# A change to a kernel

A Trainium2 kernel in raw Bass. Each change is traced through the code before it is run; then its result is given, and at the end why.

## The inputs

From the reference program:

~~~python
kernel_name = 'mk_hybrid_d2_jaxref_r8_0c78fb'
~~~

The reference program's inputs, by name, type and shape:

~~~text
L0_attn_a_x: float32 [4, 512, 128]
L0_attn_a_Wq: float32 [4, 128, 128]
L0_attn_a_Wk: float32 [4, 128, 128]
L0_attn_a_Wv: float32 [4, 128, 128]
L0_attn_a_Wo: float32 [4, 128, 128]
L0_attn_a_bo: float32 [4, 128]
L0_attn_a_ln1_g: float32 [4, 128]
L0_attn_a_ln1_b: float32 [4, 128]
L0_attn_a_W1: float32 [4, 128, 512]
L0_attn_a_b1: float32 [4, 512]
L0_attn_a_W2: float32 [4, 512, 128]
L0_attn_a_b2: float32 [4, 128]
L0_attn_a_ln2_g: float32 [4, 128]
L0_attn_a_ln2_b: float32 [4, 128]
L0_attn_b_w_attn: float32 [128, 384]
L0_attn_b_w_proj: float32 [128, 128]
L0_attn_b_embk: float32 [128, 8]
L0_attn_b_embv: float32 [128, 8]
L0_ffn_Wg: float32 [128, 8]
L0_ffn_bg: float32 [8]
L0_ffn_We: float32 [8, 128, 128]
L0_ffn_be: float32 [8, 128]
L1_attn_a_Wq: float32 [128, 128]
L1_attn_a_bq: float32 [128]
L1_attn_a_Wk: float32 [128, 128]
L1_attn_a_bk: float32 [128]
L1_attn_a_Wv: float32 [128, 128]
L1_attn_a_bv: float32 [128]
L1_attn_a_Wo: float32 [128, 128]
L1_attn_a_bo: float32 [128]
L1_attn_a_rel_k_emb: float32 [257, 8]
L1_attn_a_rel_v_emb: float32 [257, 8]
L1_attn_b_Wq: float32 [128, 128]
L1_attn_b_bq: float32 [128]
L1_attn_b_Wk: float32 [128, 128]
L1_attn_b_bk: float32 [128]
L1_attn_b_Wv: float32 [128, 128]
L1_attn_b_bv: float32 [128]
L1_attn_b_k_kernel: float32 [128, 256]
L1_attn_b_k_D: float32 [128]
L1_attn_b_ssm_kernel: float32 [128, 256]
L1_attn_b_D: float32 [128]
L1_attn_b_Wo: float32 [128, 128]
L1_attn_b_bo: float32 [128]
L1_ffn_wqkv: float32 [2, 128, 1536]
L1_ffn_q_scale: float32 [2, 64]
L1_ffn_k_scale: float32 [2, 64]
L1_ffn_wo: float32 [2, 512, 128]
L1_ffn_ln_g: float32 [2, 128]
L1_ffn_ln_b: float32 [2, 128]
L1_ffn_w1: float32 [2, 128, 682]
L1_ffn_b1: float32 [2, 682]
L1_ffn_w2: float32 [2, 341, 128]
L1_ffn_b2: float32 [2, 128]
~~~

## The kernel

This version passes the check below. Parts that the changes do not touch are left out, as marked.

~~~python
from contextlib import ExitStack
import concourse.bass as bass
from concourse import mybir
F32 = mybir.dt.float32
F32R = mybir.dt.float32r
ALU = mybir.AluOpType
ACT = mybir.ActivationFunctionType
AX = mybir.AxisListType
P = 128
C = 4
T = 512
NT = T // P
BANKS = 8
# ... lines 14 to 18 left out
HEADS_R, D_R, QG = 16, 8, 8
GROUPS = T // QG
TILES = C * GROUPS
CHUNKS = TILES // 4
# ... lines 23 to 29 stand in the diff
EV_LO, EV_W = 2 * P, 3 * P
SEG, NEAR_W = 3 * P + QG, 6 * P + QG
EXPERTS = 8
DEPTH_W, HEADS_W, D_W, WIN = 2, 8, 64, 64
# ... lines 34 to 37 left out
def columns(parts):
    at, out = 0, {}
    for name, width in parts:
        out[name] = (at, width)
        at += width
# ... lines 43 to 52 stand in the diff
WE, WE_W = columns([("experts", EXPERTS * P), ("gate", EXPERTS), ("be", P), ("bg", EXPERTS)])
WR, WR_W = columns([("q", 128), ("k", 128), ("v", 128), ("o", 128), ("bq", 1), ("bk", 1), ("bv", 1), ("bo", 1)])
WW, WW_W = columns([
# ... lines 56 to 63 left out
    def __init__(self, kind, n, k, load, stream, norm, updated, shift, affine, rotations, weighed, c=0, w=0, i=0, half=0, which=0, conv=0,
                 x="", pt=0, hp=0, src="", via="", dst="", gain=None, table=None, name="", u=0, tile=None):
# ... lines 66 to 68 left out
        self.affine, self.rotations, self.weighed = affine, rotations, weighed
        self.c, self.w, self.i = c, w, i
        self.half, self.which, self.conv = half, which, conv
        self.x, self.pt, self.hp = x, pt, hp
        self.src, self.via, self.dst = src, via, dst
# ... lines 74 to 115 left out
    banks, before, newest = [], [], [-1] * BANKS
    state = {"tile": 0, "stream": 0, "load": -1, "pool": range(BANKS)}
    lane_norm, lane_shift, lane_stream = [-1] * C, [-1] * C, [0] * C
    def add(kind, load=None, **more):
# ... lines 120 to 394 left out
        self.which, self.G, self.g = which, G, G % BATCH
        self.at = which * TILES + G
        self.batch = G // BATCH
# ... lines 398 to 405 left out
def hybrid_network(nc, ins, scratch, out):
    plan, released, bank_of, tile_before = make_plan()
    ctx = ExitStack()
    with ctx:
        def sb(name, shape, dtype=F32):
            return ctx.enter_context(nc.sbuf_tensor(name, shape, dtype))
        sems = {}
        def sem(name):
            if name not in sems:
                sems[name] = ctx.enter_context(nc.semaphore(name))
            return sems[name]
        bank = [ctx.enter_context(nc.psum_tensor(f"bank{b}", [P, T], F32)) for b in range(BANKS)]
# ... lines 418 to 423 left out
        shifted = sb("shifted", [P, C, T])
        const = sb("const", [P, CONST_W])
        slots = [sb(f"slot{s}", [P, SLOT]) for s in range(2)]
        with nc.sbuf_tensor("table", [P, 8192], F32) as table:
# ... lines 428 to 431 left out
        exact = sb("exact", [P, EXACT_W], F32R)
# ... lines 433 to 437 left out
        def carve(*shape):
            size = 1
            for s in shape:
                size *= s
            a = place[0][:, cursor[0]:cursor[0] + size]
            cursor[0] += size
            assert cursor[0] <= place[1], cursor[0]
            if len(shape) == 1:
                return a
            names = "abcde"[:len(shape)]
            return a.rearrange(f"p ({' '.join(names)}) -> p {' '.join(names)}",
                               **{n: s for n, s in zip(names[1:], shape[1:])})
# ... lines 450 to 453 left out
        PA = carve(3, LOC, 256)
        TA = carve(2, 2, T)
# ... lines 456 to 460 left out
        CN = carve(2, NB_A, LOC, 2, DH_A)
# ... lines 462 to 470 left out
        GL, GE, GG = carve(16, 8), carve(16, 8), carve(16, 8)
# ... lines 472 to 477 left out
        cursor[0] = 0
        place = [low, LOW]
# ... lines 480 to 486 stand in the diff
        cursor[0], place = 0, [halves, WORK_W - LOW]
        A4, AX4 = carve(2, 2, T), carve(2, 2, T)
        B4 = carve(2, T)
        EK_HI, EK_LO = carve(ET_W), carve(ET_W)
        place = [work, WORK_W]
        key_table = work[:, LOW + 2048:LOW + 2048 + ET_W]
# ... lines 493 to 497 left out
        at = WR_W + 2048 + T
# ... lines 499 to 501 left out
        PR = [PR3[:, 0], PR3[:, 1], PR3[:, 2], slots[1][:, WR_W + 2048:WR_W + 2048 + T]]
# ... lines 503 to 507 left out
        PW = carve(3, 4, 256)
# ... lines 509 to 515 left out
        rotary = table[:, 6144:8192].rearrange("p (a t) -> p a t", a=4)
# ... lines 517 to 524 left out
        inverse_dft = table[:, NT * 2 * DFT:NT * 2 * DFT + 2 * FT * T].rearrange("p (a t) -> p a t", a=2 * FT)
        token_io = squared[:, :, :].rearrange("p c (a f) -> p c a f", a=NT)
        token_out = centered[:, :, :].rearrange("p c (a f) -> p c a f", a=NT)
# ... lines 528 to 533 stand in the diff
            a, w = table_[name]
            s = slots[step.load % 2]
            return s[:, a + lo:a + lo + (w if width is None else width)]
# ... lines 537 to 544 stand in the diff
            return bank[bank_of[k]]
        block = ctx.enter_context(nc.Block())
        def source_ready(eng, s, c):
# ... lines 548 to 553 left out
        def reached(eng, name, count):
            if not isinstance(count, int) or count > 0:
                eng.wait_ge(sem(name), count)
        def score_columns(t):
            return t.nk * P if t.which or t.g < 4 else (t.nk - 1) * P + (t.g + 1) * QG
        def core_steps(which):
            for T_ in range(0, STEPS, 2):
                def st(work_, lag, T_=T_):
                    if 0 <= T_ - lag < TILES:
                        work_(Tile(which, T_ - lag))
                yield T_, st
        def batch_after(T_, lag):
            k, rest = divmod(T_ - lag, BATCH)
            return k if rest == 0 and 0 <= k < BATCHES else None
# ... lines 568 to 572 left out
        def _(sp):
# ... lines 574 to 577 left out
            def tables(s):
                if s.which < 2:
                    w = s.which
                    if w == 1:
                        sp.wait_ge(sem("r_head_copied"), BATCHES)
                        sp.wait_ge(sem("r_key_halves"), 2)
# ... lines 584 to 586 left out
                    if w == 0:
                        sp.dma_start(ET8[0:D_R, first:first + rows], embk).then_inc(sem("embk_loaded"), 16)
                    else:
                        for at in (P - 1, SEG + QG - 1):
                            sp.dma_start(ET8[0:D_R, at:at + rows], embk).then_inc(sem("embk_loaded"), 16)
                    sp.dma_start(padded[0:first, :], bc(embv[0:1, :], [first, D_R])).then_inc(sem("embv_padded"), 16)
                    sp.dma_start(padded[first:first + rows, :], embv).then_inc(sem("embv_padded"), 16)
# ... lines 594 to 597 left out
                    if w == 1:
                        sp.dma_start(VT, bass.AP(padded.tensor, EV_LO * D_R, [[4 * D_R, P], [D_R, 4], [1, D_R]])).then_inc(sem("embv_staged"), 16)
                        sp.dma_start(end_left, bass.AP(padded.tensor, 0, [[0, P], [1, D_R]])).then_inc(sem("embv_staged"), 16)
                        sp.dma_start(end_right, bass.AP(padded.tensor, (2 * T - 2) * D_R, [[0, P], [1, D_R]])).then_inc(sem("embv_staged"), 16)
                        relative = scratch[0]
                        sp.wait_ge(sem("embv_relative"), 2)
# ... lines 604 to 606 left out
                        sp.wait_ge(sem("embk_near"), 1)
                    else:
                        sp.wait_ge(sem("embk_widened"), 3)
                    wide = ET_W if w == 0 else NEAR_W
# ... lines 611 to 619 left out
                    else:
                        sp.wait_ge(sem("embv_relative_kept"), 32)
# ... lines 622 to 626 left out
                else:
                    sp.wait_ge(sem("r_head_copied"), 2 * BATCHES)
                    sp.dma_start(table[:, 6144:8192], ins["rotary"]).then_inc(sem("rotary_loaded"), 16)
                    sp.dma_start(table[:, 0:6144], ins["dft"]).then_inc(sem("dft_loaded"), 16)
            def weights(s):
                if s.load >= 2:
                    sp.wait_ge(sem("stream_done"), stage_ends[s.load - 2])
                src = ins["w" + s.name]
                sp.dma_start(slots[s.load % 2][:, 0:src.shape[1]], src).then_inc(sem(f"slot{s.load % 2}_loaded"), 16)
            def w_rotate(s):
                sp.wait_ge(sem("w_sin"), s.n + 1)
                step = D_W // 2
                for a in range(0, P, step):
                    to = a ^ step
                    sp.dma_start(R2[to:to + step, s.n % 3, :], RS[a:a + step, s.n % 3, :]).then_inc(sem(f"w_swapped{s.n % 3}"), 16)
            def enter(s):
                x = ins["x"][s.c].rearrange("(a p) f -> p a f", p=P)
                sp.dma_start(token_io[:, s.c], x).then_inc(sem(f"x_loaded{s.c}"), 16)
            def leave(s):
                sp.wait_ge(sem("token_out_done"), s.n + 1)
# ... lines 647 to 652 stand in the diff
                if s.kind == "w_rotate" and s.load + 1 in loads and loads[s.load + 1] not in order:
                    order.append(loads[s.load + 1])
                if s.kind in ("weights", "tables", "leave", "w_rotate") and s not in order:
# ... lines 656 to 658 left out
            sp.wait_ge(sem("out_written"), 16 * C)
        @block.tensor
        def _(pe):
# ... lines 662 to 666 left out
            def mm(o, l, r, start=True, stop=True):
                return pe.matmul(o, l, r, start=start, stop=stop)
# ... lines 669 to 680 left out
            def norm_mean(s):
                source_ready(pe, s, s.c)
                mm(take(s.k)[:, :], k_("mean"), streams[s.src][:, s.c, :]).then_inc(tile_full, 1)
            def norm_scale(s):
                pe.wait_ge(sem("norm_squared"), s.n + 1)
                mm(take(s.k)[:, :], k_("mean"), squared[:, s.c, :]).then_inc(tile_full, 1)
# ... lines 687 to 697 left out
            def a_context(s):
# ... lines 699 to 706 left out
                for u in range(1, NB_A):
                    dst = o[0:64, (u - 1) * 65:u * 65]
# ... lines 709 to 771 left out
            def gate(s):
                o = take(s.k)
                for c in range(C):
                    pe.wait_ge(sem("norm_done"), C * s.norm + c + 1)
                    for a in range(NT):
                        dst = o[:, (c * NT + a) * 8:(c * NT + a + 1) * 8]
# ... lines 778 to 808 left out
            def core(s):
# ... lines 810 to 813 left out
                pe.wait_ge(sem("r_constants"), 1)
# ... lines 815 to 821 left out
                def spread(t):
                    if t.g % 4 == 0:
# ... lines 824 to 828 left out
                        rows_ = A4 if s.which == 0 else AX4
                        for half in range(2):
                            to = QG * D_R * (1 - half)
# ... lines 832 to 843 left out
                def scores(t):
# ... lines 845 to 857 left out
                    if s.which == 0:
                        last = mm(o[:, (t.nk - 1) * P:t.nk * P], exact_("causal_query"),
# ... lines 860 to 866 stand in the diff
                        last = pe.transpose(o[:, b * P:(b + 1) * P], PR[t.G % 4][:, b * P:(b + 1) * P], ident)
                    last.then_inc(sem("r_turned"), 1)
                def embedded(t):
                    pe.wait_ge(sem("r_turn_copied"), t.at + 1)
                    if t.G % QUAD == 0:
                        reached(pe, "r_chosen", t.at // QUAD - 1)
# ... lines 873 to 877 left out
                    for j, b in enumerate(blocks):
                        apart, first = b - t.block + 1, (P - QG - QG * t.g) * D_R
                        if b < 0:
                            rows_ = k_("zeros")
                        elif s.which and t.block < 2:
                            rows_ = near_right[apart][:, first:first + QG * D_R]
                        else:
                            rows_ = value_table[:, P * D_R * apart + first:P * D_R * apart + first + QG * D_R]
                        for part in range(2):
                            to = 64 * (j % 2) + 32 * part
                            own = slice(QG // 2 * (1 - part), QG // 2 * (2 - part))
                            by_head = o[to:to + 32].rearrange("p (h q) -> p h q", h=HEADS_R)
                            last = mm(by_head[:, :, own], rows_[:, 32 * part:32 * part + 32],
                                      PT[:, t.slot, max(b, 0), :, t.cols][:, :, own],
# ... lines 892 to 897 stand in the diff
                        return
                    lane, block = divmod(k, NT)
                    nk = NT if s.which else block + 1
                    two = sorted((2 * k % 3, (2 * k + 1) % 3))
                    moving = PT[:, two[0]:two[1] + 1:two[1] - two[0]]
                    steps = [(b, i) for b in range(nk) for i in range(4)]
                    if part == 0:
                        pe.wait_ge(sem("r_values_spread"), 4 * (C * s.which + lane) + 4)
                        reached(pe, "r_head_copied", BATCHES * s.which + k)
                    for b, i in steps[-(-part * len(steps) // QG):-(-(part + 1) * len(steps) // QG)]:
                        for strip in range(4):
                            last = mm(bank[7][32 * strip:32 * strip + 32, 0:P], VS[:, b, strip, i, :], moving[:, :, b, 4 * strip + i, :],
                                      start=((b, i) == steps[0]), stop=((b, i) == steps[-1]))
                        if (b, i) == steps[-1]:
                            last.then_inc(sem("r_values"), 1)
                def fold(T_):
                    for half, lag in enumerate(FOLDS[s.which]):
                        k = batch_after(T_, lag)
                        if k is None:
                            continue
                        pe.wait_ge(sem("r_chosen"), (base + BATCH * k + QG * (half + 1)) // QUAD)
# ... lines 919 to 925 left out
                        else:
                            pe.wait_ge(sem("r_diagonal"), min(CHUNKS * 2, CHUNKS + (T_ - 4) // 4 + 1))
                            reached(pe, "r_position_copied", 4 * folds_before(s.which, T_))
                            for i in range(4):
                                for to in range(C):
                                    last = mm(bank[6][32 * to:32 * to + 32, 0:64], k_("fold")[:, 32 * i:32 * i + 32],
                                              WB[:, half, C * i + to, :], start=(i == 0), stop=(i == 3))
                        last.then_inc(sem("r_folded"), 1)
                for T_, st in core_steps(s.which):
                    st(scores, SCORES)
                    st(scores, SCORES - 1)
# ... lines 937 to 942 stand in the diff
                        values(T_)
                        values(T_ + 1)
                        fold(T_)
                        values(T_ + 2)
                        values(T_ + 3)
                pe.wait_ge(sem("r_head_copied"), BATCHES * (s.which + 1))
                if s.which:
                    pe.wait_ge(sem("r_position_added"), 2 * BATCHES)
            def r_out(s):
                o = take(s.k)[:, :]
                mm(o, wt(s, WR, "o"), centered[:, s.c, :]).then_inc(tile_full, 1)
            def w_rotate(s):
                pe.wait_ge(sem("shift_done"), C * s.shift + s.c + 1)
                mm(take(s.k)[:, :], wt(s, WW, s.x, s.pt * P, P), shifted[:, s.c, :]).then_inc(tile_full, 1)
            def w_length(s):
                pe.wait_ge(sem("w_squared"), s.n + 1)
                mm(take(s.k)[:, :], k_("pair_ones"), SQW[:, s.which, :]).then_inc(tile_full, 1)
            def w_value(s):
                mm(take(s.k)[:, :], shifted[:, s.c, s.i * P:(s.i + 1) * P], wt(s, WW, "v")).then_inc(tile_full, 1)
            def w_scores(s):
                pe.wait_ge(sem("w_scaled"), 8 * (s.n // 8) + 2 * s.hp + 2)
                banks = [take(s.k + a) for a in range(2)]
                for u in range(2):
                    i = s.i + u
                    lo = 0 if i else WIN
                    for a in range(2):
                        rows_ = slice(D_W * a, D_W * a + D_W)
# ... lines 970 to 1076 left out
        def _(act):
# ... lines 1078 to 1080 left out
            def copy(dst, src):
                return act.activation(dst, src, ACT.Identity)
# ... lines 1083 to 1111 left out
            def a_turn(s):
                i = s.i % 2
                src, dst = full(s.k), TA[:, i, 0, :]
                if s.w:
                    copy(dst, src[:, :]).then_inc(sem("a_turned_act"), 1)
# ... lines 1117 to 1119 left out
            def a_heads(s):
                act.wait_ge(sem("a_valued"), (NT - 1) * (s.n + 1))
                copy(AT, tile_of(s.tile.k)[:, :]).then_inc(sem("a_heads"), 1)
# ... lines 1123 to 1131 left out
            def gate_turn(s):
                for c in range(C):
                    copy(GST[0:8, c * T:(c + 1) * T], full(s.k + c)[0:8, :]).then_inc(sem("gate_turned"), 1)
# ... lines 1135 to 1149 left out
            def core(s):
                def turned(t):
                    act.wait_ge(sem("r_turned"), t.at + 1)
                    m = t.G // QG
                    if t.G % QG == 0 and m >= 3:
                        act.wait_ge(sem("r_values"), BATCHES * s.which + (m - 3) // 2 + 1)
                    copy(PT[:, t.slot, 0:t.nk, :, t.cols].rearrange("p b h q -> p b q h"),
                         bank[2 + t.G % 2][:, 0:t.nk * P].rearrange("p (b q h) -> p b q h", b=t.nk, q=QG))\
                        .then_inc(sem("r_turn_copied"), 1)
                def exps(t):
# ... lines 1160 to 1171 stand in the diff
                full(s.k)
                act.activation(SQW[:, s.which, :], tile_of(s.k)[:, :], ACT.Square).then_inc(sem("w_squared"), 1)
            def w_length(s):
# ... lines 1175 to 1181 left out
            def w_value(s):
                copy(VW[:, s.c % 2, s.i, :], full(s.k)[:, :]).then_inc(sem("w_v_copied"), 1)
            def w_exps(s):
                small = small_w[:, s.n % 4]
                for u in range(2):
                    lo = 64 if s.i + u else P
                    for a in range(2):
                        row = PW[:, s.n % 3, 2 * u + a, lo:256]
                        one = 2 * u + a
                        act.wait_ge(sem("w_scored"), 4 * s.n + one + 1)
# ... lines 1192 to 1196 left out
            def w_turn(s):
                copy(*turned_columns(s, 0, full(s.k))).then_inc(sem("w_turned_act"), 1)
            def w_heads(s):
                act.wait_ge(sem("w_valued"), s.n + 1)
                copy(AW[:, s.hp, :], tile_of(s.tile.k)[:, :]).then_inc(sem("w_heads_copied"), 1)
# ... lines 1202 to 1206 left out
            def h_kernels(s):
                act.wait_ge(tile_full, s.k + 1)
                copy(KNT[:, :, 0:TAPS], tile_of(s.k)[:, :].rearrange("p (a t) -> p a t", a=2)).then_inc(sem("h_taps"), 1)
                for v in range(2):
                    for part in range(2):
                        copy(SPEC[:, v, part, :], full(s.k + 1 + 2 * v + part)[:, 0:DFT]).then_inc(sem("h_spectra"), 1)
            def h_project(s):
                act.activation(KH[:, s.c, :], full(s.k)[:, :], ACT.Identity, bias=wt(s, WH, "bk")).then_inc(sem("h_projected"), 1)
                act.activation(VH[:, s.c, :], full(s.k + 1)[:, :], ACT.Identity, bias=wt(s, WH, "bv")).then_inc(sem("h_projected"), 1)
                act.activation(QH[:, s.c, :], full(s.k + 2)[:, :], ACT.Identity, bias=wt(s, WH, "bq")).then_inc(sem("h_projected"), 1)
            def h_turn(s):
                copy(KTH[:, s.n % 2, :, :].rearrange("p a t -> p (a t)"), full(s.k)[:, :]).then_inc(sem("h_turned"), 1)
            def h_forward(s):
                for part in range(2):
                    copy(XH[:, s.n % 2, part, :], full(s.k + part)[:, 0:DFT]).then_inc(sem("h_transformed"), 1)
# ... lines 1222 to 1231 left out
        def _(dve):
            chain = [0]
            def link(instruction):
                chain[0] += 1
                instruction.then_inc(sem("vector_chain"), 1)
                dve.wait_ge(sem("vector_chain"), chain[0])
# ... lines 1238 to 1240 left out
            def tables(s):
                if s.which == 2:
                    return
                if s.which == 0:
                    lo, hi = T - P, T
                    dve.wait_ge(sem("embk_loaded"), 16)
                    dve.tensor_copy(ET8[:, 0:lo], bc(ET8[:, lo:lo + 1], [D_R, lo])).then_inc(sem("embk_widened"), 1)
# ... lines 1248 to 1250 left out
                    link(dve.tensor_tensor(ET8[:, lo:2 * T - 1], ET8[:, lo:2 * T - 1], bc(ET8[:, 0:1], [D_R, 2 * T - 1 - lo]), ALU.subtract))
                    dve.memset(ET8[:, 0:lo], 0.0).then_inc(sem("embk_widened"), 1)
                    return
                dve.wait_ge(sem("embv_staged"), 48)
                row = [P, 4, D_R]
# ... lines 1256 to 1262 stand in the diff
                right, left = P - 1, SEG + QG - 1
                fills = ((right + rows, SEG, right + rows - 1), (SEG, left, left), (0, right, left), (left + rows, NEAR_W + QG - 1, left + rows - 1))
                for lo, hi, one in fills:
                    link(dve.tensor_copy(ET8[:, lo:hi], bc(ET8[:, one:one + 1], [D_R, hi - lo])))
                for lo, hi, one in ((0, right + rows, right + rows), (left, NEAR_W + QG - 1, SEG)):
                    link(dve.tensor_tensor(ET8[:, lo:hi], ET8[:, lo:hi], bc(ET8[:, one:one + 1], [D_R, hi - lo]), ALU.subtract))
# ... lines 1269 to 1274 left out
            def add_residual(s, k, stream, bias=None):
                o = full(k)[:, :]
                if bias is None:
                    step = dve.tensor_tensor(stream[:, s.c, :], o, stream[:, s.c, :], ALU.add)
                else:
                    step = dve.scalar_tensor_tensor(out=stream[:, s.c, :], in0=o, scalar=bias, in1=stream[:, s.c, :],
# ... lines 1281 to 1290 left out
            def norm_scale(s):
                dst = streams[s.dst][:, s.c, :]
# ... lines 1293 to 1297 left out
                else:
                    dve.tensor_tensor(dst, centered[:, s.c, :], squared[:, s.c, :], ALU.mult).then_inc(sem("norm_done"), 1)
# ... lines 1300 to 1303 left out
            def a_project(s):
                b = s.c % 2
                dve.wait_ge(sem("a_rounded"), 2 * s.n + 1)
                dve.scalar_tensor_tensor(out=Q_BOTH[:, b, :], in0=whole_words(Q_HI[:, b, :]), scalar=k_("low_rows"),
                                         in1=full(s.k)[:, :], op0=ALU.mult, op1=ALU.add).then_inc(sem("a_q_split"), 1)
# ... lines 1309 to 1331 left out
            def a_context(s):
# ... lines 1333 to 1335 left out
                own = CN[0:64, s.c % 2, 1:8, :, 1, :]
# ... lines 1337 to 1358 left out
            def a_weigh(s):
                dve.wait_ge(sem("a_exp"), s.n + 1)
                dve.reciprocal(small_a[:, 8 + s.i % 4, 0:LOC], small_a[:, 4 + s.i % 4, 0:LOC]).then_inc(sem("a_inverted"), 1)
# ... lines 1362 to 1365 left out
            def gate(s):
                v = "p (t e) -> p t e"
                wide = [P, 16, EXPERTS]
# ... lines 1369 to 1372 left out
                dve.tensor_tensor(GL, GG, bc(gmax.unsqueeze(2), wide), ALU.subtract).then_inc(sem("gate_shifted"), 1)
# ... lines 1374 to 1378 left out
                other, own = bc(GG.unsqueeze(2), square), bc(GG.unsqueeze(3), square)
# ... lines 1380 to 1382 left out
                link(dve.tensor_tensor(CEQ, CEQ, bc(k_("lower").unsqueeze(1), [P, 16, 64]), ALU.mult))
# ... lines 1384 to 1388 left out
                dve.tensor_tensor(GS, GL, bc(gsum2.unsqueeze(2), wide), ALU.mult).then_inc(sem("gate_done"), 1)
            def expert(s):
                if s.half == 0 and s.c == 0:
                    dve.wait_ge(sem("gate_done"), s.n // (2 * C) + 1)
                for e in range(EXPERTS):
                    for a in range(2):
# ... lines 1395 to 1398 left out
                        if e == 0:
                            step = dve.tensor_scalar(acc, o, share, None, ALU.mult)
                        else:
                            dve.wait_ge(sem("expert_scaled"), 16 * s.n + 2 * (e - 1) + a + 1)
                            step = dve.scalar_tensor_tensor(out=acc, in0=o, scalar=share, in1=acc, op0=ALU.mult, op1=ALU.add)
                        step.then_inc(sem("expert_scaled"), 1)
            def expert_out(s):
# ... lines 1406 to 1413 stand in the diff
                dve.tensor_tensor(EK_LO, key_table, whole_words(EK_HI), ALU.subtract).then_inc(sem("r_key_halves"), 1)
            def r_project(s):
                if s.which == 0:
# ... lines 1417 to 1422 stand in the diff
                link(dve.tensor_copy(QR_HI[:, s.c, :].bitcast(F32R), whole))
                dve.tensor_tensor(QR_LO[:, s.c, :], whole, QR_HI[:, s.c, :], ALU.subtract).then_inc(sem("r_q_copied"), 1)
                dve.wait_ge(sem("r_keys_copied"), C * s.which + s.c + 1)
                scalar, op = (float(D_R) ** -0.5, ALU.mult) if s.which == 0 else (wt(s, WR, "bk"), ALU.add)
# ... lines 1427 to 1438 stand in the diff
                        return
                    dve.wait_ge(sem("r_embedded"), t.at // QUAD + 1)
                    if t.G % QG == 0:
                        reached(dve, "r_folded", 2 * BATCHES * s.which + 2 * (t.batch - 1) + half + 1 if t.batch else 0)
                    four = slice(QG * (t.G % QG), QG * (t.G % QG + QUAD))
                    own = k_("own_query").rearrange("p (h q) -> p h q", h=HEADS_R)
# ... lines 1445 to 1460 left out
                def position_copy(T_):
                    for half, lag in enumerate(FOLDS[s.which]):
                        k = batch_after(T_, lag + 2)
                        if s.which == 0 or k is None:
                            continue
                        dve.wait_ge(sem("r_folded"), 2 * BATCHES + folds_before(s.which, T_))
                        if k == 0 and half == 0:
                            dve.wait_ge(sem("r_heads_cleared"), 1)
# ... lines 1469 to 1477 stand in the diff
                        dve.scalar_tensor_tensor(out=heads, in0=PH[rows_, :, :], scalar=EVC[rows_, side:side + 1], in1=heads,
                                                 op0=ALU.add, op1=ALU.add).then_inc(sem("r_position_added"), 1)
                        dve.wait_ge(sem("r_position_added"), folds_before(1, T_))
                def head_copy(T_):
                    k = batch_after(T_, VALUES + QG)
# ... lines 1483 to 1498 stand in the diff
                    position_copy(T_)
# ... lines 1500 to 1508 stand in the diff
                t = 0 if s.x == "q" else 2
                if s.n == 0:
                    dve.wait_ge(sem("rotary_loaded"), 16)
                reached(dve, "w_scaled", s.n - 2)
                dve.wait_ge(sem("w_squared"), s.n + 1)
                dve.scalar_tensor_tensor(out=R1[:, s.n % 3, :], in0=full(s.k)[:, :], scalar=wt(s, WW, s.x + "s"),
                                         in1=rotary[:, t, :], op0=ALU.mult, op1=ALU.mult).then_inc(sem("w_cos"), 1)
                dve.scalar_tensor_tensor(out=RS[:, s.n % 3, :], in0=full(s.k)[:, :], scalar=wt(s, WW, s.x + "s"),
                                         in1=rotary[:, t + 1, :], op0=ALU.mult, op1=ALU.mult).then_inc(sem("w_sin"), 1)
            def w_scale(s):
                dve.wait_ge(sem("w_added"), s.n + 1)
                dve.wait_ge(sem("w_inverse"), s.n + 1)
                dve.scalar_tensor_tensor(out=(QW if s.x == "q" else KW)[:, s.pt, :], in0=RNW[:, s.which, :], scalar=1e12,
                                         in1=R1[:, s.n % 3, :], op0=ALU.min, op1=ALU.mult).then_inc(sem("w_scaled"), 1)
            def w_scores(s):
                small = small_w[:, s.n % 4]
                banks = [full(s.k + a) for a in range(2)]
                for u in range(2):
                    lo = 64 if s.i + u else P
                    for a in range(2):
                        one = 2 * u + a
# ... lines 1530 to 1536 left out
            def w_weigh(s):
                dve.wait_ge(sem("w_exp"), s.n + 1)
                dve.reciprocal(small_w[:, s.n % 4, 8:12], small_w[:, s.n % 4, 4:8]).then_inc(sem("w_inverted"), 1)
            def w_out(s):
                add_residual(s, s.k, inner)
            def w_mlp(s):
                for j in range(HT_W):
                    o = full(s.k + 2 * j + 1)[:, :]
                    dve.wait_ge(sem("w_gelu"), HT_W * s.n + j + 1)
                    dve.scalar_tensor_tensor(out=HW[:, s.n % 2, j, :], in0=o, scalar=wt(s, WW, "b1a", j, 1),
                                             in1=GW[:, s.n % 2, j, :], op0=ALU.add, op1=ALU.mult).then_inc(sem("w_gated"), 1)
# ... lines 1548 to 1576 left out
        def _(pool):
# ... lines 1578 to 1603 left out
            def gate(s):
                if s.n == 0:
                    pool.wait_ge(sem("value_table"), 32)
                    rows_ = value_table.rearrange("p (x d) -> p x d", d=D_R)
                    pool.tensor_tensor(rows_, rows_, bc(far_before[:, 0:D_R].unsqueeze(1), [P, EV_W, D_R]), ALU.subtract)\
                        .then_inc(sem("value_table_relative"), 1)
            def core(s):
# ... lines 1611 to 1613 left out
                def spread(t):
# ... lines 1615 to 1626 left out
                    elif s.which:
# ... lines 1628 to 1631 left out
                        wide = [P, 4 * QG, C, HEADS_R // C]
# ... lines 1633 to 1635 left out
                def lane_values(T_):
# ... lines 1637 to 1642 left out
                    if lane:
                        pool.wait_ge(sem("r_values"), BATCHES * s.which + NT * lane)
                    for i in range(4):
                        dst = VS[:, :, :, i, D_R * i:D_R * i + D_R].rearrange("p b s d -> p (b s) d")
# ... lines 1647 to 1649 left out
                        else:
                            step = pool.tensor_tensor(dst, src, bc(far_before[:, 0:D_R].unsqueeze(1), [P, 4 * NT, D_R]), ALU.add)
                        step.then_inc(sem("r_values_spread"), 1)
# ... lines 1653 to 1658 left out
            def a_weigh(s):
                lo = 0 if s.w else P
                pool.wait_ge(sem("a_inverted"), s.n + 1)
                row = PA[:, s.i % 3, :, lo:256]
                pool.tensor_tensor(row, row, bc(small_a[:, 8 + s.i % 4, 0:LOC].unsqueeze(2), [P, LOC, 256 - lo]), ALU.mult)\
                    .then_inc(sem("a_weighed"), 1)
            def w_weigh(s):
                pool.wait_ge(sem("w_inverted"), s.n + 1)
                row = PW[:, s.n % 3, :, 64:256]
                pool.tensor_tensor(row, row, bc(small_w[:, s.n % 4, 8:12].unsqueeze(2), [P, 4, 192]), ALU.mult).then_inc(sem("w_weighed"), 1)
# ... lines 1669 to 1679 left out
            for s in plan:
                if s.kind in parts:
                    parts[s.kind](s)
# ... lines 1683 to 1696 stand in the diff
    put("spread_mask", p[:, None] // D_R == np.arange(HEADS_R)[None, :])
    x = np.arange(192)[None, :]
    put("repeat", (p[:, None] % D_R == x % D_R) & (x // 64 == 1))
    put("diag_query", p[:, None] % 64 // D_R == p[None, :] // HEADS_R)
    put("causal_query", p[:, None] == p[None, :] // HEADS_R)
# ... lines 1702 to 1722 left out
    rotary = np.stack([cos * scale, sin * scale, cos / scale, sin / scale], 1).reshape(P, 4 * T).astype(np.float32)
    theta = np.pi * (np.arange(DFT) + 0.5) / DFT
    turn = np.arange(T)[:, None] * theta[None, :]
    forward = np.concatenate([np.cos(turn), -np.sin(turn)], 1).reshape(NT, P, 2 * DFT).transpose(1, 0, 2)
# ... lines 1727 to 1733 stand in the diff
    def pack(name, names, width, parts):
        a = np.zeros((P, width), np.float32)
        for key, value in parts.items():
            at, w = names[key]
            value = value.reshape(value.shape[0], -1)
# ... lines 1739 to 1803 left out
~~~

## The check

Each version is built for the chip and then run in the instruction-level simulator with its race detector on. The run must end, and the outputs must be finite and agree with the reference within bounds. A version can fail by a data race, a semaphore race, a deadlock, NaN or inf, wrong values, a read of memory that it has not written, or a refusal by the build. The simulator fills memory that was never written with NaN and refuses most reads of bytes that still belong to an earlier tile.

## Change 1, to the kernel above

~~~diff
--- before.py
+++ after.py
@@ -23,7 +23,7 @@
 BATCH = 16
 BATCHES = TILES // BATCH
 SCORES, TURN, EMBED, CHOSEN, QUAD = 6, 8, 12, 14, 4
-FOLDS, VALUES = ((24, 28), (20, 28)), 24
+FOLDS, VALUES, INVERSE = ((24, 28), (24, 28)), 24, 22
 STEPS = TILES + BATCH + 2
 assert STEPS % 2 == 0
 ET_W = 2 * T - QG
@@ -43,10 +43,10 @@
     return out, at
 CONST, CONST_W = columns([
     ("ident", 128), ("mean", 128), ("ones", 128), ("pair_ones", 128), ("own_query", 128), ("fold", 128),
-    ("zeros", 64), ("spread_mask", 16), ("repeat", 192), ("causal_query", 128), ("causal_rows", 248), ("diag_query", 128), ("local_mask", 256),
-    ("low_rows", 1), ("swap_mask", 64), ("window_mask", 192), ("linear_mask", 64), ("lower", 64), ("eps", 4)])
-EXACT_W = sum(CONST[name][1] for name in ("repeat", "causal_query", "causal_rows"))
-WORK_W, LOW = 23328, 16168
+    ("zeros", 64), ("spread_mask", 16), ("diag_query", 128), ("local_mask", 256),
+    ("head_rows", 128), ("swapped_rows", 128), ("row_query", 8), ("low_rows", 1), ("swap_mask", 64), ("window_mask", 192), ("linear_mask", 64), ("lower", 64), ("eps", 4)])
+EXACT, EXACT_W = columns([("repeat", 192), ("causal_query", 128), ("causal_rows", 248)])
+WORK_W, LOW = 23776, 16616
 WA, WA_W = columns([
     ("q_loc", 128), ("k_loc", 128), ("qkv", 256), ("o", 128), ("w1", HID_A), ("w2", HID_A),
     ("bo", 1), ("g1", 1), ("b1n", 1), ("b1", 4), ("b2", 1), ("g2", 1), ("b2n", 1)])
@@ -480,7 +480,8 @@
         QR_HI, QR_LO = squared, inner
         VR = normed[:, :, :].rearrange("p c (a f) -> p c a f", a=NT)
         PR3 = carve(3, T)
-        NBR, RSR, RIR = carve(4), carve(8), carve(8)
+        NBR, RSR, RIR = carve(4), carve(2, BATCH), carve(BATCH)
+        SPREAD_INVERSE, INVERSE_SUMS = carve(P), carve(2, P)
         VS = carve(NT, 4, 4, 32)
         PT = carve(3, NT, HEADS_R, QG * QG)
         PH, EVC = carve(C, 64), carve(3)
@@ -528,6 +529,7 @@
         def k_(name):
             a, w = CONST[name]
             return const[:, a:a + w]
+        exact_staged = shifted[:, :, :].rearrange("p c t -> p (c t)")[:, 0:EXACT_W]
         ident = k_("ident")
         eps_col = k_("eps")
         def wt(step, table_, name, lo=0, width=None):
@@ -537,8 +539,8 @@
         def bc(ap, shape):
             return ap.broadcast_to(shape)
         def exact_(name):
-            a, w = CONST[name]
-            return exact[:, a - CONST["repeat"][0]:a - CONST["repeat"][0] + w]
+            a, w = EXACT[name]
+            return exact[:, a:a + w]
         def whole_words(ap):
             return ap.bitcast(F32)
         def tile_of(k):
@@ -647,6 +649,7 @@
                 sp.dma_start(out[s.c].rearrange("(a p) f -> p a f", p=P), token_out[:, s.c])\
                     .then_inc(sem("out_written"), 16)
             sp.dma_start(const[:, :], ins["const"]).then_inc(sem("const_loaded"), 16)
+            sp.dma_start(exact_staged, ins["exact"]).then_inc(sem("exact_loaded"), 16)
             order = [s for s in plan if s.kind == "enter"] + [s for s in plan if s.kind == "weights"][:2]
             loads = {s.load: s for s in plan if s.kind == "weights"}
             for s in plan:
@@ -860,7 +863,7 @@
                                   exact_("causal_rows")[:, P - QG - QG * t.g:2 * P - QG - QG * t.g], start=False)
                     last.then_inc(sem("r_scores"), 1)
                 def turn(t):
-                    pe.wait_ge(sem("r_normal"), t.at + 1)
+                    pe.wait_ge(sem("r_exp"), t.at + 1)
                     reached(pe, "r_turn_copied", t.at - 1)
                     o = bank[2 + t.G % 2]
                     for b in range(t.nk):
@@ -892,6 +895,16 @@
                                       start=(j < 2), stop=(j + 2 >= len(blocks)))
                     if t.G % QUAD == QUAD - 1:
                         last.then_inc(sem("r_embedded"), 1)
+                def inverse(T_):
+                    k = batch_after(T_, INVERSE + 2)
+                    if k is None:
+                        return
+                    pe.wait_ge(sem("r_inverse_spread"), BATCHES * s.which + k + 1)
+                    reached(pe, "r_inverse_copied", BATCHES * s.which + k)
+                    last = mm(bank[7][:, P:2 * P], k_("head_rows"), SPREAD_INVERSE)
+                    if s.which:
+                        last = mm(bank[7][:, 2 * P:3 * P], k_("swapped_rows"), SPREAD_INVERSE)
+                    last.then_inc(sem("r_inverse"), 1)
                 def values(T_):
                     k, part = divmod(T_ - VALUES, BATCH)
                     if not (0 <= k < BATCHES and part < QG):
@@ -937,6 +950,7 @@
                     st(spread, SCORES - 2)
                     st(turn, TURN)
                     st(turn, TURN - 1)
+                    inverse(T_)
                     if T_ % QUAD == 0:
                         for j in range(QUAD):
                             st(embedded, EMBED - j)
@@ -1160,12 +1174,21 @@
                     act.wait_ge(sem("r_max"), t.at + 1)
                     n = score_columns(t)
                     act.activation(PR[t.G % 4][:, 0:n], bank[t.G % 2][:, 0:n], ACT.Exp, bias=NBR[:, t.G % 4:t.G % 4 + 1],
-                                   accum_out=RSR[:, t.G % 8:t.G % 8 + 1]).then_inc(sem("r_exp"), 1)
+                                   accum_out=RSR[:, t.batch % 2, t.g:t.g + 1]).then_inc(sem("r_exp"), 1)
+                def inverse(T_):
+                    k = batch_after(T_, INVERSE + 2)
+                    if k is None:
+                        return
+                    act.wait_ge(sem("r_inverse"), BATCHES * s.which + k + 1)
+                    reached(act, "r_head_copied", BATCHES * s.which + k)
+                    copy(INVERSE_SUMS[:, 0:1 + s.which, :], bank[7][:, P:(2 + s.which) * P].rearrange("p (a t) -> p a t", a=1 + s.which))\
+                        .then_inc(sem("r_inverse_copied"), 1)
                 for T_, st in core_steps(s.which):
                     st(exps, SCORES)
                     st(exps, SCORES - 1)
                     st(turned, TURN)
                     st(turned, TURN - 1)
+                    inverse(T_)
             def w_rotate(s):
                 if s.c == 0 and s.pt == 0 and s.x == "q":
                     act.wait_ge(sem("norm_done"), C * (s.norm + 1))
@@ -1256,7 +1279,7 @@
                 dve.tensor_tensor(VT_LEFT, VT, bc(end_left.unsqueeze(1), row), ALU.subtract).then_inc(sem("embv_relative"), 1)
                 dve.tensor_tensor(VT_RIGHT, VT, bc(end_right.unsqueeze(1), row), ALU.subtract).then_inc(sem("embv_relative"), 1)
                 for a, end in enumerate((end_left, end_right)):
-                    link(dve.tensor_tensor(PH[:, 0, 0:D_R], end, k_("repeat")[:, 64:64 + D_R], ALU.mult))
+                    link(dve.tensor_tensor(PH[:, 0, 0:D_R], end, whole_words(exact_("repeat"))[:, 64:64 + D_R], ALU.mult))
                     link(dve.tensor_reduce(out=EVC[:, a:a + 1], in_=PH[:, 0, 0:D_R], axis=AX.X, op=ALU.add))
                 dve.wait_ge(sem("embk_loaded"), 48)
                 rows = 2 * P + 1
@@ -1406,8 +1429,8 @@
                 add_residual(s, s.k, outer)
             def r_tables(s):
                 if s.which == 0:
-                    a = CONST["repeat"][0]
-                    dve.tensor_copy(exact[:, :], const[:, a:a + EXACT_W]).then_inc(sem("r_constants"), 1)
+                    dve.wait_ge(sem("exact_loaded"), 16)
+                    dve.tensor_copy(exact[:, :], exact_staged).then_inc(sem("r_constants"), 1)
                 dve.wait_ge(sem("key_table"), 16 * 2 * QG * (s.which + 1))
                 dve.tensor_copy(EK_HI, key_table).then_inc(sem("r_key_halves"), 1)
                 dve.wait_ge(sem("r_key_halves"), 2 * s.which + 1)
@@ -1417,6 +1440,7 @@
                     whole = full(s.k)[:, :]
                 else:
                     if s.c == 0:
+                        link(dve.tensor_tensor(EVC[:, 0:2], EVC[:, 0:2], bc(wt(s, WR, "bv"), [P, 2]), ALU.add))
                         dve.tensor_scalar(EVC[:, 2:3], wt(s, WR, "bq"), float(D_R) ** -0.5, None, ALU.mult).then_inc(sem("r_bias_scaled"), 1)
                     dve.wait_ge(sem("r_q_whole"), s.c + 1)
                     whole = centered[:, s.c, :]
@@ -1427,12 +1451,16 @@
                 dve.scalar_tensor_tensor(out=KR_LO[:, s.c, :], in0=tile_of(s.k + 1)[:, :], scalar=scalar,
                                          in1=whole_words(KR_HI[:, s.c, :]), op0=op, op1=ALU.subtract).then_inc(sem("r_keys_split"), 1)
             def core(s):
-                def normal(t):
-                    inverse = RIR[:, t.G % 8:t.G % 8 + 1]
-                    row = PR[t.G % 4][:, 0:score_columns(t)]
-                    dve.wait_ge(sem("r_exp"), t.at + 1)
-                    link(dve.reciprocal(inverse, RSR[:, t.G % 8:t.G % 8 + 1]))
-                    dve.tensor_scalar(row, row, inverse, None, ALU.mult).then_inc(sem("r_normal"), 1)
+                def inverse(T_):
+                    k = batch_after(T_, INVERSE)
+                    if k is None:
+                        return
+                    dve.wait_ge(sem("r_exp"), s.which * TILES + BATCH * (k + 1))
+                    reached(dve, "r_inverse", BATCHES * s.which + k)
+                    link(dve.reciprocal(RIR, RSR[:, k % 2, :]))
+                    wide = [P, BATCH, QG]
+                    dve.tensor_tensor(SPREAD_INVERSE.rearrange("p (t q) -> p t q", q=QG), bc(RIR.unsqueeze(2), wide),
+                                      bc(k_("row_query").unsqueeze(1), wide), ALU.mult).then_inc(sem("r_inverse_spread"), 1)
                 def chosen(t):
                     half = t.G // QG % 2
                     if t.G % QUAD:
@@ -1469,9 +1497,12 @@
                         lane, block = divmod(k, NT)
                         to = block * P + 64 * half
                         rows_ = slice(32 * lane, 32 * lane + 32)
+                        dve.wait_ge(sem("r_inverse_copied"), BATCHES + k + 1)
+                        dve.wait_ge(sem("r_head_copied"), BATCHES + sum(VALUES + QG + BATCH * one < T_ for one in range(BATCHES)))
                         for one in range(C):
-                            copied = dve.tensor_copy(PH[rows_, one, :], bank[6][32 * one:32 * one + 32, 0:64])
-                            copied.then_inc(sem("r_position_copied"), 1)
+                            own = slice(32 * one, 32 * one + 32)
+                            dve.tensor_tensor(PH[rows_, one, :], bank[6][own, 0:64], INVERSE_SUMS[own, 1, 64 * half:64 * half + 64], ALU.mult)\
+                                .then_inc(sem("r_position_copied"), 1)
                         dve.wait_ge(sem("r_position_copied"), 4 * folds_before(1, T_))
                         side = 0 if block >= 2 else 1
                         heads = centered[rows_, :, to:to + 64]
@@ -1483,16 +1514,20 @@
                     if k is None:
                         return
                     dve.wait_ge(sem("r_values"), BATCHES * s.which + k + 1)
+                    dve.wait_ge(sem("r_inverse_copied"), BATCHES * s.which + k + 1)
                     if s.which == 0:
                         dve.wait_ge(sem("r_folded"), 2 * k + 2)
                     lane, block = divmod(k, NT)
                     places = [(0, 0, P)] if halves_of(k)[0] == 0 else [(0, 64, 64), (64, 0, 64)]
                     for to, src, n in places:
                         dst, o = centered[:, lane, block * P + to:block * P + to + n], bank[7][:, src:src + n]
+                        weigh = INVERSE_SUMS[:, 0, to:to + n]
                         if s.which == 0:
-                            last = dve.tensor_copy(dst, o)
+                            last = dve.tensor_tensor(dst, o, weigh, ALU.mult)
                         else:
-                            last = dve.scalar_tensor_tensor(out=dst, in0=o, scalar=wt(s, WR, "bv"), in1=dst, op0=ALU.add, op1=ALU.add)
+                            weighed = PH.rearrange("p a q -> p (a q)")[:, to:to + n]
+                            link(dve.tensor_tensor(weighed, o, weigh, ALU.mult))
+                            last = dve.tensor_tensor(dst, dst, weighed, ALU.add)
                     last.then_inc(sem("r_head_copied"), 1)
                 for T_, st in core_steps(s.which):
                     st(chosen, CHOSEN)
@@ -1500,9 +1535,8 @@
                     head_copy(T_)
                     st(maxima, SCORES)
                     st(maxima, SCORES - 1)
-                    st(normal, SCORES)
                     st(diagonal, SCORES - 2)
-                    st(normal, SCORES - 1)
+                    inverse(T_)
             def r_out(s):
                 add_residual(s, s.k, outer, wt(s, WR, "bo") if s.which else None)
             def w_rotate(s):
@@ -1683,14 +1717,18 @@
 def shape_constants():
     import numpy as np
     p = np.arange(P)
-    const = np.zeros((P, CONST_W), np.float32)
+    const, exact = np.zeros((P, CONST_W), np.float32), np.zeros((P, EXACT_W), np.float32)
     def put(name, a):
-        at, w = CONST[name]
-        const[:a.shape[0], at:at + w] = a
+        whole, (at, w) = (const, CONST[name]) if name in CONST else (exact, EXACT[name])
+        whole[:a.shape[0], at:at + w] = a
     put("ident", np.eye(P))
     put("mean", np.full((P, P), 1.0 / P))
     put("ones", np.ones((P, P)))
     put("pair_ones", p[:, None] // D_W == p[None, :] // D_W)
+    row = p[:, None] % HEADS_R
+    put("head_rows", row == p[None, :] // D_R)
+    put("swapped_rows", row == C * (p[None, :] % 32 // D_R) + p[None, :] // 32)
+    put("row_query", p[:, None] // HEADS_R == np.arange(QG)[None, :])
     put("low_rows", np.where(p[:, None] % 32 < DH_A, 0.0, -1.0))
     put("own_query", QG - 1 - p[:, None] % 64 // D_R == p[None, :] % QG)
     put("fold", (p[None, :] // 32 == p[None, :] % 32 // D_R) & (p[:, None] % D_R == p[None, :] % D_R))
@@ -1727,7 +1765,7 @@
     inverse = np.concatenate([np.cos(turn).T, -np.sin(turn).T], 0) / DFT
     inverse = inverse.reshape(2 * FT, P, T).transpose(1, 0, 2)
     dft = np.concatenate([forward.reshape(P, -1), inverse.reshape(P, -1)], 1).astype(np.float32)
-    return {"const": const, "rotary": rotary, "dft": dft}
+    return {"const": const, "exact": exact, "rotary": rotary, "dft": dft}
 def lay_out(inputs):
     import numpy as np
     arrays = {}
~~~

### Trace

1. The hunks, in order.
- `FOLDS[1]` goes from (20, 28) to (24, 28), and `INVERSE` = 22 is new.
- `repeat`, `causal_query` and `causal_rows` leave `const` for a new input `exact`. `head_rows`, `swapped_rows` and `row_query` join `const`. `WORK_W` and `LOW` each grow by 448.
- `RSR` becomes [2,16] and `RIR` [16]. `SPREAD_INVERSE` [128] and `INVERSE_SUMS` [2,128] are new.
- `exact_staged` is a view of `shifted`, and `exact_` indexes `EXACT`.
- sync: one more DMA, semaphore `exact_loaded`.
- tensor: `turn` waits `r_exp`; `inverse` writes bank 7, columns 128:384.
- scalar: the sums go to the new `RSR`; `inverse` copies bank 7 into `INVERSE_SUMS`.
- vector: `tables` reads `exact`, and `r_tables` copies the staged rows. `bv` goes into `EVC`. `normal` is replaced by `inverse`. `position_copy` and `head_copy` multiply by the inverse.
- host: the new constants and the `exact` array.

2. Space. Low region growth: `RSR` 8→32, `RIR` 8→16, plus 128 and 256, makes 416, under the 448 added. `halves` stays 23776−16616 = 7160. `const` loses 568 and gains 264, so SBUF grows by 144 floats net, 576 bytes. The total cannot be formed from the printed lines.

3. Staging. Is `exact_staged` intact at `r_tables`? DVE waits `exact_loaded` 16 and then copies. The first writer of `shifted` stands in omitted lines; the printed readers that name `shifted` are the `w_` steps, which follow the r cores. No printed line contradicts it. `tables(1)` reads `exact` after the core of which 0 on the same DVE, far behind the copy, with many chain waits between.

4. Removed `normal`. It held a wait on `r_exp` t+1 and an increment of `r_normal`.
- `turn` now waits `r_exp` directly, which is the producer of PR.
- PR[t%4] overwrite: at step T, ACT writes t = T−6 and T−5. In step T−2 it ran `turned` for T−10 and T−9, waiting `r_turned`, so PE has read PR of t−4. Closed.
- NBR[t%4]: `maxima(t)` may overwrite while `exps(t-4)` reads? Scores of t reuse bank t%2, whose guard is in left-out lines. That bank cannot be rewritten legally before exps(t−2), so a valid guard orders this too.

5. `RSR`. Batch k is summed at `RSR[k%2]`. DVE inverse(k) runs at T = 22+16k and waits `r_exp` 16(k+1); for k=0, 16. Tile 16k+15 is exponentiated at step 20+16k. Overwriting belongs to batch k+2, whose first exps follows `r_max` at step 38+16k, after the linked reciprocal. Closed.

6. Algebra. SPREAD_INVERSE[row, 8t+q] is the inverse where row//16 == q. `head_rows` selects row%16 == m//8, so column 8t+q holds the right head. The fold puts head 4i+to at partition 32·to+8i+d, and `swapped_rows` gives 4(p%32//8)+p//32, the same. `weigh` uses `to`, the true query column, even when the halves are swapped. `bv` moves from head_copy to `EVC[rows_, side]`; positions cover each (partition, slot) once, so it is added once. Values agree.

7. Operands. `tensor_tensor` takes one PSUM input and one SBUF input with equal start partitions (`own`). The PH output at another quadrant matches the former copy. Legal.

8. Bank 7 accumulation. Do the new `start=True` matmuls destroy an open group? Values of batch k run in T steps 24+16k and 28+16k, parts 0..7. `inverse(T_)` for k is at 24+16k, called before `values(T_)`; batch k−1 closed in step 12+16k. For k=15: inverse 264, values 264 and 268, head_copy 272 < 274. A later `start` in values clears bits only, so inverse data stays. The groups do not interleave.

9. Bank 7 against head_copy(k−1). DVE runs head_copy(k−1) at 16+16k, before its inverse at 22+16k, which links a reciprocal and then raises `r_inverse_spread`. PE waits for that. ACT waits `r_head_copied` ≥ k before overwriting `INVERSE_SUMS`. Ordered.

10. Bank 7, ACT read against PE values. ACT waits `r_inverse` k+1 and then reads `bank[7][:, P:(2 + s.which) * P]`. On PE, after `last.then_inc(sem("r_inverse"), 1)`, come the embedded tiles T−12..T−9, then `values(T_)` writing `bank[7][32 * strip:..., 0:P]`. What makes the values wait for the copy?
- Part 0 waits only `r_values_spread` and `r_head_copied` ≥ 16·which+k. The latter is the previous batch's head copy; for k=0 of core 0 it is no wait at all.
- The embedded wait on `r_turn_copied` is for at most tile T−9, copied by ACT in step T−2, before its own inverse.
- `r_inverse_copied` k+1 is awaited only by DVE in head_copy and position_copy, and by PE at the next batch's inverse.
First trip, T=24: PE inverse(0), embedded tiles 12..15, values part 0. ACT at T=24 may still be in exps(18) or exps(19). Middle trip k=5, T=104: same, with `r_head_copied` ≥ 5 met since step 96. Last, T=264: same.
The columns are disjoint, but the bank and all four quadrants are shared. The Trainium skill's PSUM page states that a TensorE write and a ScalarE read in one bank × quadrant collide even at disjoint columns, and must be semaphore-guarded by bank. Nothing printed guards this pair. Embedded's lines 873 to 877 are left out. Elsewhere the kernel keeps this discipline: `w_rotate` on DVE waits `w_squared` before reading the bank ACT reads.

11. Deadlock. ACT inverse at 24+16k needs PE's same step, which needs DVE step 22+16k, which needs exps of step 20+16k. position_copy at 26+16k needs the fold and ACT of step 24. Its head-copied count is k for both halves (26 and 30 are below 32). Each wait looks backward. The WB half 0 refill at 30+16k waits for the fold at 24+16k. No cycle.

12. Weighing. Arithmetic, counts and buffer reuse hold. The one fault is step 10: ACT's copy out of bank 7 and PE's values matmuls into bank 7 are unordered from the first batch. Whether it is reported depends on the detector working by bank. The forecast is a PSUM bank conflict; a pass is the main alternative.

Verdict before the run: it fails with a data race (chance of passing: 40 in 100).

### Result

The version failed with a data race.

~~~text
PsumBankConflict: PSUM bank conflict (core 0): PE WRITE(bank7) and the earlier Activation READ(bank7) both use PSUM bank 7, partitions 0-31, and nothing orders them: the earlier instruction is Activation instruction #712 and engine PE is only synchronized with Activation instructions through #707.
Prior Instruction I-24375 : ACT Activation wait:S[r_inverse]>=1 out=[dt.float32@low_set+1716:[[16616, 128], [1, 128]]] in=[dt.float32@bank7_set+128:[[512, 128], [1, 128]], 0, 1, 0] func=ActivationFunctionType.Identity  update:S[r_inverse_copied]++1
Current Instruction I-4745 :  PE Matmult wait:S[r_values_spread]>=4 out=[dt.float32@bank7_set:[[512, 32], [1, 128]]] in=[dt.float32@low_set+4020:[[16616, 128], [4096, 2], [1, 64]], dt.float32@low_set+1972:[[16616, 128], [1, 32]]] start_tensor_calc=True stop_tensor_calc=False tile_size=(128, 32) tile_position=(0, 0) 
~~~

## Trying a fix

Step 10 found this. The PE matmul waiting `r_values_spread` >= 4 is `values` part 0 of batch 0; Activation #712, incrementing `r_inverse_copied`, is the copy it never awaits, since PE knows Activation only through #707. Part 0 must wait for that batch's copy.

~~~diff
--- before.py
+++ after.py
@@ -918,4 +918,5 @@
                         pe.wait_ge(sem("r_values_spread"), 4 * (C * s.which + lane) + 4)
                         reached(pe, "r_head_copied", BATCHES * s.which + k)
+                        pe.wait_ge(sem("r_inverse_copied"), BATCHES * s.which + k + 1)
                     for b, i in steps[-(-part * len(steps) // QG):-(-(part + 1) * len(steps) // QG)]:
                         for strip in range(4):
~~~

PE's `values` writes to bank 7 now follow the copy of their own batch. No cycle appears: at T = 24+16k the copy needs `r_inverse` from PE earlier in that step, and `r_head_copied` k from step 16+16k. One increment per batch fits the count k+1 in both cores. No space changes. The remaining risk is a second fault past the first batch, in core 1's fold and bias paths or in left-out lines around `shifted`. Chance of passing: 82 in 100.

The patched version passed the check.

The pass bears out the cause; the patched version was not run on a chip. The patch cures the fault: part 0 of each batch now waits for that batch's copy, giving up any overlap of the two. No other place needs mending. The older `reached` on `r_head_copied` beside it is now implied, because ACT waits for the same count before copying; it adds no order. The run shows no second fault.

## Why change 1 failed

The Trainium skill's PSUM page gives the rule: a TensorE write and a ScalarE read must be ordered by bank and quadrant, even at disjoint columns. Before the change the printed reader of bank 7 was DVE's `head_copy`, so the `r_head_copied` wait sufficed. On hardware that page reports `PSUM_COLLISION`, status 1004 and wrong data for colliding readers. How often the two would overlap was not run.

The trace in hindsight. The forecast before the run was right, and step 10 decided it. Recounts hold: 144 floats net in step 2, batch 15's head copy at step 272, and `r_head_copied` 5 reached at step 96.

The result settles step 12's doubt whether the detector goes by bank: it objects at disjoint columns. It also shows that the left-out lines 873 to 877 of `embedded` supply no sufficient wait for the first batch. Step 3 (first writer of `shifted`) and part of step 4 (the score bank's guard) rested on left-out lines; the patched version's pass shows no fault at either. The trace named no second fault.

To carry over. When a change puts a new result and its ScalarE copy into spare columns of a PSUM bank that TensorE also writes, check that the next TensorE write to that bank, in any 32-partition quadrant that the copy reads, is ordered after that copy. Disjoint columns and a wait for the previous batch do not order the pair.
